# A change to a kernel

A Trainium2 kernel in Tile for eight cores. Each change is traced through the code before it is run; then its result is given, and at the end why.

## The inputs

From the reference program:

~~~python
kernel_name = 'mk_metaformer_d2_conv_nchw256_c907f2'
~~~

The reference program's inputs, by name, type and shape, before any split over the cores:

~~~text
x: bfloat16 [1, 256, 64, 64]
L0_conv_w_qkv: bfloat16 [768, 256]
L0_conv_w_proj: bfloat16 [256, 256]
L0_conv_temperature: bfloat16 [8, 1, 1]
L0_ffn_router_w: bfloat16 [8, 256]
L0_ffn_w1: bfloat16 [8, 256, 256]
L0_ffn_b1: bfloat16 [8, 256]
L0_ffn_w2: bfloat16 [8, 256, 256]
L0_ffn_b2: bfloat16 [8, 256]
L1_conv_theta_w: bfloat16 [128, 256]
L1_conv_theta_b: bfloat16 [128]
L1_conv_phi_w: bfloat16 [128, 256]
L1_conv_phi_b: bfloat16 [128]
L1_conv_g_w: bfloat16 [128, 256]
L1_conv_g_b: bfloat16 [128]
L1_conv_wz_w: bfloat16 [256, 128]
L1_conv_wz_b: bfloat16 [256]
L1_ffn_Wg: bfloat16 [256, 8]
L1_ffn_bg: bfloat16 [8]
L1_ffn_W1: bfloat16 [8, 256, 1024]
L1_ffn_b1: bfloat16 [8, 1024]
L1_ffn_W2: bfloat16 [8, 1024, 256]
L1_ffn_b2: bfloat16 [8, 256]
~~~

## The kernel

This version passes the check below. Parts that the changes do not touch are left out, as marked.

~~~python
import math
import concourse.bass as bass
import concourse.tile as tile
from concourse import mybir
from concourse.kernels.custom_comms.mesh import tile_mesh_allgather_device, tile_mesh_alltoall_device
F32 = mybir.dt.float32
BF = mybir.dt.bfloat16
ACT = mybir.ActivationFunctionType
ALU = mybir.AluOpType
AX = mybir.AxisListType
LOGIT_CAP = 32.0
GROUPS = [list(range(8))]
def input_shard_spec():
    return {"x": (None, None, ("core_a", "core_b", "hbm"), None)}
def kernel(tc, ins, outs):
    nc = tc.nc
    out = outs[0]
    xd = ins["x"][:, :, :, :].rearrange("a (k p) h w -> p (a k) (h w)", p=128)
    from contextlib import ExitStack
    with ExitStack() as es, ExitStack() as pa:
        const = es.enter_context(tc.sbuf_pool(name="const", bufs=1))
        wpool = es.enter_context(tc.sbuf_pool(name="wts", bufs=1))
# ... lines 23 to 30 left out
        xown = kq.tile([128, 2, 512], BF, name="xown")
        nc.sync.dma_start(out=xown[:], in_=xd)
        wq_n = st_.tile([128, 6, 256], BF, name="wq_n")
        wsrc = ins["L0_conv_w_qkv"][:, :].rearrange("(j p) c -> p j c", p=128)
        nc.scalar.dma_start(out=wq_n[:, 0:4], in_=wsrc[:, 0:4])
        temp = const.tile([128, 8], BF, name="temp")
        nc.sync.dma_start(out=temp[:], in_=ins["L0_conv_temperature"][:, :, :].rearrange("h a b -> (a b) h").to_broadcast([128, 8]))
        nc.scalar.dma_start(out=wq_n[:, 4:6], in_=wsrc[:, 4:6])
        wlate = kq.tile([128, 2, 256], BF, name="wlate")
        def nat(name, shape, src):
            t = wpool.tile(shape, BF, name=name)
            nc.sync.dma_start(out=t[:], in_=src)
            return t
# ... lines 44 to 59 left out
        ident = const.tile([128, 128], BF, name="ident")
# ... lines 61 to 63 left out
        qm = [kq.tile([128, 4, 512], BF, name=f"qm{i}") for i in range(2)]
        dummy = st_.tile([128, 512], BF, name="dummy")
        nc.vector.memset(dummy[:], 0.0)
        invn = const.tile([128, 1], BF, name="invn")
        nc.vector.memset(invn[:], 1.0 / 256.0)
        ones_row = const.tile([1, 128], BF, name="ones_row")
        nc.vector.memset(ones_row[:], 1.0)
        blk = const.tile([128, 4], BF, name="blk")
# ... lines 72 to 76 left out
        lnb = const.tile([128, 1], F32, name="lnb")
        nc.vector.memset(lnb[:], 18.0 * math.log(2.0))
        identd = const.tile([128, 2, 2, 64], BF, name="identd")
        identf = const.tile([128, 128], F32, name="identf")
        nc.gpsimd.tensor_copy(out=identf[:], in_=ident[:])
        tmx = const.tile([1, 2], F32, name="tmx")
# ... lines 83 to 86 left out
        big = const.tile([1, 1], mybir.dt.int32, name="big")
        nc.gpsimd.tensor_scalar(out=big[:], in0=tmx[:, 0:1], scalar1=LOGIT_CAP * LOGIT_CAP, scalar2=None, op0=ALU.is_gt)
        x0 = act.tile([128, 4, 256], BF, name="x0")
        projT = wpool.tile([128, 2, 256], BF, name="projT")
        routT = wpool.tile([128, 2, 8], F32, name="routT")
        thT_w = wpool.tile([128, 2, 128], BF, name="thT_w")
        phT_w = wpool.tile([128, 2, 128], BF, name="phT_w")
        gT_w = wpool.tile([128, 2, 128], BF, name="gT_w")
        wzT = wpool.tile([128, 256], BF, name="wzT")
        b1b = wpool.tile([128, 64], F32, name="b1b")
        b1a = wpool.tile([128, 16], F32, name="b1a")
        thbf = wpool.tile([128, 1], F32, name="thbf")
        phbf = wpool.tile([128, 1], F32, name="phbf")
        nc.gpsimd.tensor_copy(out=thbf[:], in_=thb[:])
        nc.gpsimd.tensor_copy(out=phbf[:], in_=phb[:])
        x2 = act.tile([128, 4, 256], F32, name="x2")
        cb0 = act.tile([128, 4, 8], F32, name="cb0")
        cbT0 = act.tile([8, 4, 128], BF, name="cbT0")
        thT0 = act.tile([128, 4, 2, 128], BF, name="thT0")
        aps = pa.enter_context(tc.psum_pool(name="aps", bufs=1))
        mps = pa.enter_context(tc.psum_pool(name="mps", bufs=1))
        sup = ExitStack()
        ups = sup.enter_context(tc.psum_pool(name="ups", bufs=1))
        def al_m(shape, dt):
            return mps.tile(shape, dt, name="m")
        kmine = [kq.tile([128, 256], BF, name=f"kmine{i}") for i in range(4)]
        qsend = [kq.tile([128, 8, 2, 32], BF, name=f"qsend{i}") for i in range(4)]
        vmine = kq.tile([128, 4, 4, 2, 33], BF, name="vmine")
        kall = [kq.tile([128, 8, 256], BF, name=f"kall{i}") for i in range(4)]
        qall = [kq.tile([128, 8, 64], BF, name=f"qall{i}") for i in range(4)]
        vall = [kq.tile([128, 8, 264], BF, name=f"vall{i}") for i in range(4)]
        nc.gpsimd.memset(vmine[:].rearrange("p a t h d -> p (a t h) d")[:, :, 32:33], 1.0)
        xsq = st_.tile([128, 2, 512], BF, name="xsq")
        wsum = kq.tile([128, 6], F32, name="wsum")
        wq_c = st_.tile([128, 6, 256], BF, name="wq_c")
        wTk = kq.tile([128, 2, 256], BF, name="wTk")
        wTv = st_.tile([128, 2, 256], BF, name="wTv")
        wTq = kq.tile([128, 2, 4, 128], BF, name="wTq")
        junk = st_.tile([128, 256], BF, name="junk")
        wslot = {2: "ua", 0: "ub", 4: "ue", 5: "uf", 3: "ue", 1: "ud"}
        def wmean(j, on_act):
            if on_act:
                nc.scalar.activation(out=junk[:], in_=wq_n[:, j], func=ACT.Copy, scale=1.0 / 256.0, accum_out=wsum[:, j:j + 1])
            else:
                nc.vector.tensor_reduce(out=wsum[:, j:j + 1], in_=wlate[:, j // 2] if j in (1, 3) else wq_n[:, j], axis=AX.X, op=ALU.add)
                nc.vector.tensor_scalar(out=wsum[:, j:j + 1], in0=wsum[:, j:j + 1], scalar1=1.0 / 256.0, scalar2=None, op0=ALU.mult)
        def wtrans(j, late=False):
# ... lines 134 to 136 left out
            pt = al_m(sh_, F32) if late else ups.tile(sh_, F32, name=wslot[j])
# ... lines 138 to 146 left out
            (nc.vector.tensor_copy if late else nc.scalar.copy)(out=dst, in_=pt[:])
        def late_qk():
            for j in (3, 1):
                wmean(j, False)
                yield
                yield True
                wtrans(j, True)
                yield True
        def stat_mm(i, sr):
            for tb in range(4):
                for k in range(2):
                    nc.tensor.matmul(out=st[:, i, tb:tb + 1], lhsT=sr[:, k, tb * 128:(tb + 1) * 128], rhs=invn[:],
                                     start=(k == 0), stop=(k == 1))
        mean = st_.tile([128, 2, 4], F32, name="mean")
        m2 = st_.tile([128, 4], F32, name="m2")
        var = st_.tile([128, 4], F32, name="var")
        veps = kq.tile([128, 6, 2, 2], F32, name="veps")
        lnv = st_.tile([128, 4], F32, name="lnv")
        rstd = st_.tile([128, 4], F32, name="rstd")
        def stats():
            nc.vector.tensor_copy(out=mean[:], in_=st[:])
            nc.vector.tensor_tensor(out=m2[:], in0=mean[:, 0], in1=mean[:, 0], op=ALU.mult)
            nc.vector.scalar_tensor_tensor(out=var[:], in0=mean[:, 1], scalar=1e-6, in1=m2[:], op0=ALU.add, op1=ALU.subtract)
            nc.vector.tensor_scalar(out=veps[:, 0:2], in0=var[:].rearrange("p (h t) -> p t h", h=2).unsqueeze(3).to_broadcast([128, 2, 2, 2]),
                                    scalar1=1e-24, scalar2=None, op0=ALU.mult)
            nc.vector.tensor_scalar(out=veps[:, 2:6].rearrange("p t a b -> p t (a b)"), in0=var[:].unsqueeze(2).to_broadcast([128, 4, 4]),
                                    scalar1=1e-24, scalar2=None, op0=ALU.mult)
        def qk_mm(p, i, o):
            if i == 0:
                for hf in range(2):
                    for k in range(2):
                        nc.tensor.matmul(out=o[64 * hf:64 * hf + 64], lhsT=wTk[:, k, 64 * p:64 * p + 64],
                                         rhs=xown[:, k, hf * 256:(hf + 1) * 256], start=(k == 0), stop=(k == 1))
            else:
                for k in range(2):
                    nc.tensor.matmul(out=o, lhsT=wTq[:, k, p], rhs=xown[:, k, (i - 1) * 256:i * 256], start=(k == 0), stop=(k == 1))
        def qk_ss(i, sq, ss):
            for t2 in range(2):
                nc.tensor.matmul(out=ss[:, 2 * i + t2], lhsT=sq[:, i, t2 * 128:(t2 + 1) * 128], rhs=blk[:], start=True, stop=True)
        def qk_floor(ss):
            ssc = prep.tile([128, 6, 4], F32, name="ssc")
            nc.vector.tensor_tensor(out=ssc[:], in0=ss, in1=veps[:].rearrange("p t a b -> p t (a b)"), op=ALU.max)
            return ssc
        def qk_ln(ssc):
            nc.scalar.activation(out=ssc[:], in_=ssc[:], func=ACT.Ln, scale=2.0 ** 36)
        def qk_exp(ssc):
            rn = prep.tile([128, 6, 4], F32, name="rnk")
            nc.scalar.activation(out=rn[:], in_=ssc[:], func=ACT.Exp, scale=-0.5, bias=lnb[:])
            return rn
        def qk_rnx(p, i, rn):
            rnx = prep.tile([128, 2, 4, 32], BF, name=f"rnx{i}")
            if i == 1:
                tq = temp[:, 2 * p:2 * p + 2].unsqueeze(1).to_broadcast([128, 8, 2])
                nc.vector.tensor_tensor(out=rn[:, 2:6].rearrange("p t (a h) -> p (t a) h", a=2),
                                        in0=rn[:, 2:6].rearrange("p t (a h) -> p (t a) h", a=2), in1=tq, op=ALU.mult)
            nc.vector.tensor_copy(out=rnx[:], in_=rn[:, 2 * i:2 * i + 2].unsqueeze(3).to_broadcast([128, 2, 4, 32]))
            return rnx
        def qk_bc(p, i, rnx, raw, o):
            for t2 in range(2):
                nc.tensor.matmul(out=o[:, t2 * 128:(t2 + 1) * 128], lhsT=rnx[:, t2].rearrange("p h d -> p (h d)"), rhs=ident[:], start=True, stop=True)
            if i == 0:
                nc.vector.tensor_tensor(out=kmine[p][:], in0=o, in1=raw[:, 0], op=ALU.mult)
            else:
                nc.vector.tensor_tensor(out=qsend[p][:, :, :, 16 * (i - 1):16 * i].rearrange("p r j g -> p g r j"),
                                        in0=o.rearrange("p (g r j) -> p g r j", r=8, j=2),
                                        in1=raw[:, i].rearrange("p (g r j) -> p g r j", r=8, j=2), op=ALU.mult)
        def ksend(p):
            tile_mesh_allgather_device(tc, kall[p][:], kmine[p][:], "R p f -> S p R f", replica_groups=GROUPS, stream=f"k{p}")
        def qsend_(p):
            tile_mesh_alltoall_device(tc, qall[p][:], qsend[p][:].rearrange("p r j g -> p r (j g)"), replica_groups=GROUPS, stream=f"q{p}")
        def vsend(p):
            tile_mesh_allgather_device(tc, vall[p][:], vmine[:, p].rearrange("p t h d -> p (t h d)"), "R p f -> S p R f",
                                       replica_groups=GROUPS, stream=f"v{p}")
        def qmask(p):
            for rg in range(4):
                nc.vector.tensor_copy(out=qm[p % 2][32 * rg:32 * rg + 32, rg].rearrange("p (j s g) -> p j s g", j=2, s=8),
                                      in_=qall[p][32 * rg:32 * rg + 32].rearrange("p s (j g) -> p j s g", j=2))
        def qk_gen(p):
            sq = prep.tile([128, 3, 256], BF, name="ksq")
            raw = prep.tile([128, 3, 256], BF, name="kraw")
            for i in range(3):
                o = al_m([128, 256], F32)
                qk_mm(p, i, o[:])
                nc.vector.tensor_copy(out=raw[:, i], in_=o[:])
                nc.vector.tensor_tensor(out=sq[:, i], in0=raw[:, i], in1=raw[:, i], op=ALU.mult)
                yield i < 2
            yield True
            ss = al_m([128, 6, 4], F32)
            for i in range(3):
                qk_ss(i, sq, ss)
            ssc = qk_floor(ss[:])
            yield
            yield
            qk_ln(ssc)
            yield
            rn = qk_exp(ssc)
            yield
            rx = [qk_rnx(p, i, rn) for i in range(3)]
            yield
            yield True
            for i in range(3):
                o = al_m([128, 256], F32)
                qk_bc(p, i, rx[i], raw, o[:])
                if i == 0:
                    ksend(p)
                yield i < 2
            qsend_(p)
            vsend(p)
        def tr(dst, srcs, n=128):
            pt = al_m([128, len(srcs), n], BF)
            for i, s_ in enumerate(srcs):
                nc.tensor.transpose(out=pt[:, i], in_=s_, identity=ident[:n, :n])
            nc.vector.tensor_copy(out=dst, in_=pt[:])
        def late_weights():
            for j in range(2):
                tr(projT[:, :, j * 128:(j + 1) * 128], [wp_n[:, j, k * 128:(k + 1) * 128] for k in range(2)])
                yield True
            tr(routT[:], [rt_n[:, k * 128:(k + 1) * 128] for k in range(2)], n=8)
            yield True
            tr(b1a[:].unsqueeze(1), [b1a_n[:]], n=16)
            yield True
            for p in range(4):
                pt = al_m([128, 2, 128], BF)
                for j in range(2):
                    for k in range(2):
                        nc.tensor.transpose(out=pt[64 * j:64 * j + 64, k], in_=xown[:, k, j * 256 + p * 64:j * 256 + p * 64 + 64],
                                            identity=ident[:])
                nc.vector.tensor_copy(out=x0[:, p].rearrange("p (k c) -> p k c", k=2), in_=pt[:])
                yield True
            for d, s_ in ((thT_w, th_n), (phT_w, ph_n), (gT_w, g_n)):
                tr(d[:], [s_[:, k * 128:(k + 1) * 128] for k in range(2)])
                yield True
            tr(wzT[:].rearrange("p (j c) -> p j c", j=2), [wz_n[:, j] for j in range(2)])
            yield True
            tr(b1b[:].unsqueeze(1), [b1b_n[:]], n=64)
        with tc.manual_schedule(engines={mybir.EngineType.PE, mybir.EngineType.Activation, mybir.EngineType.DVE}):
            nc.scalar.preload_act_table_set("natural_log_exp_and_others")
            dm = ups.tile([128, 512], F32, name="ud")
# ... lines 285 to 295 left out
            sq0 = prep.tile([128, 3, 256], BF, name="ksq")
            raw0 = prep.tile([128, 3, 256], BF, name="kraw")
            ss0 = al_m([128, 6, 4], F32)
            kr = ups.tile([128, 256], F32, name="uc")
            qr = ups.tile([128, 2, 256], F32, name="ud")
# ... lines 301 to 320 left out
            kb = ups.tile([128, 256], F32, name="ua")
            qk_bc(0, 0, rx0[0], raw0, kb[:])
            ksend(0)
            qb_ = ups.tile([128, 2, 256], F32, name="ub")
# ... lines 325 to 335 left out
            for t2 in range(2):
                vp = (ups if t2 else aps).tile([128, 2, 256], F32, name="uc" if t2 else "av")
# ... lines 338 to 340 left out
                        nc.tensor.matmul(out=vp[:, i], lhsT=xown[:, k, tb * 128:(tb + 1) * 128], rhs=wTv[:, k],
                                         start=(k == 0), stop=(k == 1))
                for i in range(2):
                    tb = t2 * 2 + i
                    nc.scalar.activation(out=vmine[:, :, tb, :, 0:32], in_=vp[:, i].rearrange("p (a h d) -> p a h d", a=4, h=2),
                                         func=ACT.Copy, scale=rstd[:, tb:tb + 1])
            vsend(0)
        sup.close()
        sps = pa.enter_context(tc.psum_pool(name="sps", bufs=3))
        w1a = wpool.tile([128, 8, 2, 256], BF, name="w1a")
        w2a = wpool.tile([128, 8, 2, 256], BF, name="w2a")
        w1b = wpool.tile([128, 8, 2, 1024], BF, name="w1b")
        w2b = wpool.tile([128, 8, 8, 256], BF, name="w2b")
        for w in (w1a, w2a, w1b, w2b):
            nc.gpsimd.tensor_copy(out=w[0:1, :, 0, 0], in_=vall[0][0:1, :, 0])
        nc.gpsimd.tensor_copy(out=wlate[0:1, :, 0:4], in_=vall[0][0:1, 0:2, 0:4])
        nc.sync.dma_start(out=wlate[:], in_=wsrc[:, 1:4:2])
        nc.sync.dma_start(out=w1a[:], in_=ins["L0_ffn_w1"][:, :, :].rearrange("e (k p) h -> p e k h", p=128))
        nc.sync.dma_start(out=w2a[:], in_=ins["L0_ffn_w2"][:, :, :].rearrange("e (k p) h -> p e k h", p=128))
        w1s = ins["L1_ffn_W1"][:, :, :].rearrange("e (k p) h -> p e k h", p=128)
        w2s = ins["L1_ffn_W2"][:, :, :].rearrange("e (k p) h -> p e k h", p=128)
        for e in range(8):
            nc.sync.dma_start(out=w1b[:, e], in_=w1s[:, e])
            nc.sync.dma_start(out=w2b[:, e], in_=w2s[:, e])
        sst.close()
        hc = es.enter_context(tc.sbuf_pool(name="hc", bufs=1))
        cbB = [hc.tile([128, 8, 128], BF, name=f"cbB{p}") for p in range(3)]
        hpre = [hc.tile([128, 16, 128], BF, name=f"hpre{p}") for p in range(3)]
        attn = [act.tile([128, 4, 64], BF, name=f"attn{p}") for p in range(4)]
        def gating(lg, cb, full, tanh):
            n = lg.shape[1]
            lgs = bp.tile([128, n, 8], F32, name="lgs")
            nc.vector.tensor_copy(out=lgs[:], in_=lg)
            m8 = bp.tile([128, n, 8], F32, name="m8")
            for tb in range(n):
                nc.vector.max(out=m8[:, tb], in_=lgs[:, tb])
            d = bp.tile([128, n, 8], F32, name="d_")
            if tanh:
                hm = bp.tile([128, n, 1], F32, name="hm")
                nc.vector.tensor_tensor(out=hm[:], in0=m8[:, :, 0:1], in1=m8[:, :, 1:2], op=ALU.add)
                nc.vector.scalar_tensor_tensor(out=d[:], in0=hm[:].to_broadcast([128, n, 8]), scalar=-0.5, in1=lgs[:], op0=ALU.mult, op1=ALU.add)
            else:
                nc.vector.tensor_tensor(out=d[:], in0=lgs[:], in1=m8[:, :, 0:1].to_broadcast([128, n, 8]), op=ALU.subtract)
            mk = bp.tile([128, n, 8], F32, name="mk")
            nc.vector.tensor_tensor(out=mk[:], in0=lgs[:], in1=m8[:, :, 1:2].to_broadcast([128, n, 8]), op=ALU.is_ge)
            yield
            yield
            ex = bp.tile([128, n, 8], F32, name="ex")
            nc.scalar.activation(out=ex[:], in_=d[:], func=ACT.Tanh if tanh else ACT.Exp)
            yield
            if tanh:
                nc.vector.tensor_scalar(out=ex[:], in0=ex[:], scalar1=0.5, scalar2=0.5, op0=ALU.mult, op1=ALU.add)
                if not full:
                    nc.vector.tensor_tensor(out=cb, in0=mk[:], in1=ex[:], op=ALU.mult)
                    return
            nc.vector.tensor_tensor(out=mk[:], in0=mk[:], in1=ex[:], op=ALU.mult)
            sm = bp.tile([128, n], F32, name="sm")
            nc.vector.tensor_reduce(out=sm[:], in_=mk[:], axis=AX.X, op=ALU.add)
            if tanh:
                nc.vector.tensor_scalar(out=sm[:], in0=sm[:], scalar1=1e-12, scalar2=None, op0=ALU.max)
            else:
                z = bp.tile([128, n], F32, name="z")
                nc.vector.tensor_reduce(out=z[:], in_=ex[:], axis=AX.X, op=ALU.add)
                nc.vector.scalar_tensor_tensor(out=sm[:], in0=z[:], scalar=1e-12, in1=sm[:], op0=ALU.mult, op1=ALU.max)
            rs = bp.tile([128, n, 1], F32, name="rs")
            nc.vector.reciprocal(out=rs[:, :, 0], in_=sm[:])
            nc.vector.tensor_tensor(out=cb, in0=mk[:], in1=rs[:].to_broadcast([128, n, 8]), op=ALU.mult)
        def ln_stats(src, mv):
            bst = bp.tile([128, 6], F32, name="bnst")
            nc.vector.bn_stats(out=bst[:], in_=src)
            nc.vector.bn_aggr(out=mv, in_=bst[:])
        def ln_rstd(rstd_, mv, eps):
            ve = bp.tile([128, 4, 1], F32, name="lnve")
            n = rstd_.shape[1]
            nc.vector.tensor_scalar(out=ve[:, 0:n], in0=mv[:, :, 1:2], scalar1=eps, scalar2=None, op0=ALU.add)
            yield
            yield
            nc.scalar.activation(out=ve[:, 0:n], in_=ve[:, 0:n], func=ACT.Ln)
            yield
            nc.scalar.activation(out=rstd_, in_=ve[:, 0:n], func=ACT.Exp, scale=-0.5)
            yield
        def run_to(g_, n):
            for _ in range(n):
                next(g_)
        def run(g_):
            for _ in g_:
                pass
        def block_front(p, al):
            pr = al([128, 256], F32)
            for j in range(2):
                for kk in range(2):
                    nc.tensor.matmul(out=pr[64 * j:64 * j + 64], lhsT=attn[p][:, 2 * j + kk], rhs=projT[:, kk], start=(kk == 0), stop=(kk == 1))
            x1 = bp.tile([128, 256], F32, name="x1")
            nc.vector.tensor_tensor(out=x1[:], in0=pr[:], in1=x0[:, p], op=ALU.add)
            mv = bp.tile([128, 1, 2], F32, name="mv")
            ln_stats(x1[:], mv[:, 0])
            rs_ = bp.tile([128, 1, 1], F32, name="lnr")
            yield from ln_rstd(rs_[:], mv[:], 1e-5)
            th = bp.tile([128, 256], F32, name="th")
            nc.vector.tensor_scalar(out=th[:], in0=x1[:], scalar1=mv[:, 0, 0:1], scalar2=rs_[:, 0], op0=ALU.subtract, op1=ALU.mult)
            nc.gpsimd.tensor_tensor(out=x2[:, p], in0=x1[:], in1=th[:], op=ALU.add)
            yield True
            tp = al([128, 2, 128], F32)
            t32 = bp.tile([128, 2, 128], F32, name="t32")
            for k in range(2):
                nc.tensor.transpose(out=tp[:, k], in_=th[:, k * 128:(k + 1) * 128], identity=identf[:])
                if k == 0:
                    yield True
            nc.vector.tensor_copy(out=thT0[:, p], in_=tp[:])
            nc.vector.tensor_copy(out=t32[:], in_=tp[:])
            yield
            yield True
            lg = al([128, 1, 8], F32)
            for k in range(2):
                nc.tensor.matmul(out=lg[:, 0], lhsT=t32[:, k], rhs=routT[:, k], start=(k == 0), stop=(k == 1))
            yield from gating(lg[:], cb0[:, p:p + 1], True, p == 3)
            yield
        def block_h(p, al, direct):
            for g in range(4 if direct else 8):
                n = 4 if direct else 2
                hp_ = al([128, n, 128], F32)
                for i in range(n):
                    em = n * g + i
                    e, m = em // 2, em % 2
                    for k in range(2):
                        nc.tensor.matmul(out=hp_[:, i], lhsT=w1a[:, e, k, m * 128:(m + 1) * 128], rhs=thT0[:, p, k], start=(k == 0), stop=(k == 1))
                nc.vector.tensor_tensor(out=hpre[p][:, n * g:n * g + n], in0=hp_[:],
                                        in1=b1a[:, n * g:n * g + n].unsqueeze(2).to_broadcast([128, n, 128]), op=ALU.add)
                yield True
        def block_cb(p, al):
            cbx = bp.tile([128, 8, 128], BF, name="cbx")
            nc.vector.tensor_copy(out=cbx[:], in_=cb0[:, p].unsqueeze(2).to_broadcast([128, 8, 128]))
            yield True
            for q in range(4):
                cp = al([128, 2, 128], F32)
                for i in range(2):
                    nc.tensor.matmul(out=cp[:, i], lhsT=cbx[:, 2 * q + i], rhs=ident[:], start=True, stop=True)
                nc.vector.tensor_copy(out=cbB[p][:, 2 * q:2 * q + 2], in_=cp[:])
                yield True
            ct = al([8, 128], F32)
            nc.tensor.transpose(out=ct[:], in_=cb0[:, p], identity=identf[:])
            nc.vector.tensor_copy(out=cbT0[:, p], in_=ct[:])
            yield True
        def block_in_attention(p):
            yield from block_front(p, al_m)
            queue.append(block_h(p, al_m, False))
            queue.append(block_cb(p, al_m))
        def block_y(p, al, act_done):
            hv = hpre[p][:].rearrange("p (e m) t -> p e m t", m=2)
            if not act_done:
                nc.scalar.activation(out=hpre[p][:], in_=hpre[p][:], func=ACT.Gelu)
            yield
            for m in range(2):
                nc.vector.tensor_tensor(out=hv[:, :, m], in0=hv[:, :, m], in1=cbB[p][:], op=ALU.mult)
            y = al([128, 256], F32)
            nc.tensor.matmul(out=y[:], lhsT=cbT0[:, p], rhs=b2a[:], start=True, stop=False)
            for em in range(16):
                nc.tensor.matmul(out=y[:], lhsT=hpre[p][:, em], rhs=w2a[:, em // 2, em % 2], start=False, stop=(em == 15))
            nc.vector.tensor_tensor(out=x2[:, p], in0=y[:], in1=x2[:, p], op=ALU.add)
        units = [(p, r, t2, hf, hh) for p in range(4) for r in range(8) for t2 in range(2) for hf in range(2) for hh in range(2)]
        batches = [units[u:u + 2] for u in range(0, len(units), 2)]
        avs = {}
        queue = [qk_gen(1), late_qk(), late_weights(), qk_gen(2), qk_gen(3)]
        uses_pe = {}
        def emit_s(b):
            us = batches[b]
            s = sps.tile([128, 2, 512], F32, name="s")
            for x_, (p, r, t2, hf, hh) in enumerate(us):
                rg = 64 * hf + 32 * hh
                if r + t2 + rg == 0:
                    qmask(p)
                nc.tensor.matmul(out=s[:, x_], lhsT=kall[p][:, r, t2 * 128:(t2 + 1) * 128], rhs=qm[p % 2][:, rg // 32], start=True, stop=True)
            pt = pp.tile([128, 2, 512], BF, name="p")
            nc.scalar.activation(out=pt[:, 0:len(us)], in_=s[:, 0:len(us)], func=ACT.Exp)
            return pt
        def emit_av(b, pt):
            for x_, (p, r, t2, hf, hh) in enumerate(batches[b]):
                first = r + t2 + hf + hh == 0
                if first:
                    avs[0] = aps.tile([128, 2, 4, 33], F32, name="av")
                av = avs[0]
                last = r == 7 and t2 + hf == 2
                vv = vall[p][:, r].rearrange("p (t h d) -> p t h d", t=4, h=2)[:, hf * 2 + t2, hh]
                for qb in range(4):
                    nc.tensor.matmul(out=av[:, hh, qb], lhsT=pt[:, x_, qb * 128:(qb + 1) * 128], rhs=vv,
                                     start=(first and qb == 0), stop=last, skip_group_check=True)
                if last and hh == 1:
                    rc = bp.tile([128, 2, 4], F32, name="rc")
                    nc.vector.reciprocal(out=rc[:], in_=av[:, :, :, 32])
                    for h2 in range(2):
                        nc.vector.tensor_tensor(out=attn[p][:, :, h2 * 32:(h2 + 1) * 32], in0=av[:, h2, :, 0:32],
                                                in1=rc[:, h2].unsqueeze(2).to_broadcast([128, 4, 32]), op=ALU.mult)
                    if p < 3:
                        queue.append(block_in_attention(p))
        with tc.manual_schedule(engines={mybir.EngineType.PE, mybir.EngineType.Activation}):
            ptiles = {b: emit_s(b) for b in range(3)}
            for b in range(len(batches)):
                if b + 3 < len(batches):
                    ptiles[b + 3] = emit_s(b + 3)
                emit_av(b, ptiles.pop(b))
                busy = False
                for g_ in queue[0:2]:
                    pe = uses_pe.get(g_, True)
                    if pe and busy:
                        continue
                    busy |= pe
                    r_ = next(g_, "end")
                    if r_ == "end":
                        queue.remove(g_)
                    uses_pe[g_] = bool(r_)
            while queue:
                run(queue.pop(0))
        def guarded_attention():
            for p in range(4):
                qmask(p)
                qp = qm[p % 2]
                av = aps.tile([128, 2, 4, 33], F32, name="av")
                for hh in range(2):
                    nmb = bp.tile([128, 4], BF, name="g_nmb")
                    for qb in range(4):
                        mx = bp.tile([128, 8], F32, name="g_mx")
                        for hf in range(2):
                            for r in range(0, 8, 4):
                                s = sps.tile([128, 2, 512], F32, name="s")
                                for i in range(2):
                                    nc.tensor.matmul(out=s[:, i], lhsT=qp[:, 2 * hf + hh, qb * 128:(qb + 1) * 128],
                                                     rhs=kall[p][:, r + 2 * i:r + 2 * i + 2].rearrange("p r t -> p (r t)"), start=True, stop=True)
                                c = 2 * hf + r // 4
                                nc.vector.tensor_reduce(out=mx[:, c:c + 1], in_=s[:].rearrange("p a b -> p (a b)"), axis=AX.X, op=ALU.max)
                        nc.vector.tensor_reduce(out=nmb[:, qb:qb + 1], in_=mx[:, 0:4], axis=AX.X, op=ALU.max, negate=True)
                    nrow = bp.tile([1, 512], BF, name="g_nrow")
                    np_ = al_m([1, 512], F32)
                    for qb in range(4):
                        nc.tensor.matmul(out=np_[:, qb * 128:(qb + 1) * 128], lhsT=nmb[:, qb:qb + 1], rhs=ident[:], start=True, stop=True)
                    nc.vector.tensor_copy(out=nrow[:], in_=np_[:])
                    for u in range(32):
                        r, t2, hf = u // 4, (u // 2) % 2, u % 2
                        if hf == 0:
                            s = sps.tile([128, 2, 512], F32, name="s")
                            pt = pp.tile([128, 2, 512], BF, name="p")
                        nc.tensor.matmul(out=s[:, hf], lhsT=kall[p][:, r, t2 * 128:(t2 + 1) * 128], rhs=qp[:, 2 * hf + hh], start=True, stop=False)
                        nc.tensor.matmul(out=s[:, hf], lhsT=ones_row[:], rhs=nrow[:], start=False, stop=True)
                        if hf == 0:
                            continue
                        nc.scalar.activation(out=pt[:], in_=s[:], func=ACT.Exp)
                        vv = vall[p][:, r].rearrange("p (t h d) -> p t h d", t=4, h=2)
                        for hf in range(2):
                            for qb in range(4):
                                nc.tensor.matmul(out=av[:, hh, qb], lhsT=pt[:, hf, qb * 128:(qb + 1) * 128], rhs=vv[:, hf * 2 + t2, hh],
                                                 start=(hh == 0 and u == 1 and hf == 0 and qb == 0), stop=(u == 31 and hf == 1), skip_group_check=True)
                rc = bp.tile([128, 2, 4], F32, name="rc")
                nc.vector.reciprocal(out=rc[:], in_=av[:, :, :, 32])
                for h2 in range(2):
                    nc.vector.tensor_tensor(out=attn[p][:, :, h2 * 32:(h2 + 1) * 32], in0=av[:, h2, :, 0:32],
                                            in1=rc[:, h2].unsqueeze(2).to_broadcast([128, 4, 32]), op=ALU.mult)
                if p < 3:
                    for g_ in (block_front(p, al_m), block_h(p, al_m, False), block_cb(p, al_m)):
                        run(g_)
        need_max = nc.values_load(big[0:1, 0:1], min_val=0, max_val=1)
        with tc.If(need_max > 0):
            guarded_attention()
        pa.close()
        with ExitStack() as pb:
            ps = pb.enter_context(tc.psum_pool(name="ps", bufs=4))
            hp = pb.enter_context(tc.psum_pool(name="hp", bufs=4))
            hbs = ExitStack()
            hb = hbs.enter_context(tc.sbuf_pool(name="hb", bufs=2, side="right"))
            the_p = hbs.enter_context(tc.sbuf_pool(name="the_p", bufs=3, side="right"))
            cvs = ExitStack()
            cv = cvs.enter_context(tc.sbuf_pool(name="cv", bufs=1, side="right"))
            t1 = pb.enter_context(tc.sbuf_pool(name="t1", bufs=1))
            cbB.append(cv.tile([128, 8, 128], BF, name="cbB3"))
            hpre.append(cv.tile([128, 16, 128], BF, name="hpre3"))
            def al_p(shape, dt):
                return ps.tile(shape, dt, name="ps")
            def al_h(shape, dt):
                return hp.tile(shape, dt, name="h")
            def to_ch(dst, src, dt, idn, pool, also=None):
                for k in range(2):
                    pt = pool([128, 4, 2, 64], dt)
                    for p in range(4):
                        nc.tensor.transpose(out=pt[:, p].rearrange("p j i -> p (j i)"), in_=src[:, p, k * 128:(k + 1) * 128], identity=idn)
                    for i, d in enumerate([dst] if also is None else [dst, also]):
                        dv = d[:, k].rearrange("p (j b i) -> p j b i", j=2, b=4)
                        (nc.vector.tensor_copy if i == 0 else nc.scalar.copy)(out=dv, in_=pt[:].rearrange("p b j i -> p j b i"))
            mhalf = t1.tile([128, 1], F32, name="mhalf")
            nc.gpsimd.memset(mhalf[:], -0.5)
            iota = t1.tile([128, 1024], mybir.dt.float16, name="iota")
            tri = t1.tile([128, 128], BF, name="tri")
            ones_sq = t1.tile([128, 128], BF, name="ones_sq")
            iota_i = cv.tile([128, 1024], mybir.dt.int32, name="iota_i")
# ... lines 632 to 634 left out
            wgf = t1.tile([128, 2, 8], F32, name="wgf")
            nc.gpsimd.tensor_copy(out=wgf[:], in_=wg[:])
            wgc = t1.tile([128, 2, 8], F32, name="wgc")
            nc.gpsimd.affine_select(out=tri[:], in_=ones_sq[:], compare_op=ALU.is_gt, fill=0.0, base=0, pattern=[[1, 128]], channel_multiplier=-1)
            with tc.manual_schedule(engines={mybir.EngineType.Activation, mybir.EngineType.PE, mybir.EngineType.DVE}):
                for p in range(3):
                    nc.scalar.activation(out=hpre[p][:], in_=hpre[p][:], func=ACT.Gelu)
                def hmul(p, m):
                    hv = hpre[p][:].rearrange("p (e m) t -> p e m t", m=2)
                    nc.vector.tensor_tensor(out=hv[:, :, m], in0=hv[:, :, m], in1=cbB[p][:], op=ALU.mult)
                mv4 = t1.tile([128, 4, 2], F32, name="mv4")
                def y_mm(p):
                    y = ps.tile([128, 256], F32, name="ps")
                    nc.tensor.matmul(out=y[:], lhsT=cbT0[:, p], rhs=b2a[:], start=True, stop=False)
                    for m in range(2):
                        for e in range(8):
                            nc.tensor.matmul(out=y[:], lhsT=hpre[p][:, 2 * e + m], rhs=w2a[:, e, m], start=False, stop=(m == 1 and e == 7))
                    return y
                def y_add(p, y):
                    nc.vector.tensor_tensor(out=x2[:, p], in0=y[:], in1=x2[:, p], op=ALU.add)
                    ln_stats(x2[:, p], mv4[:, p])
                def h3(g):
                    hp_ = al_h([128, 4, 128], F32)
                    for i in range(4):
                        em = 4 * g + i
                        for k in range(2):
                            nc.tensor.matmul(out=hp_[:, i], lhsT=w1a[:, em // 2, k, (em % 2) * 128:(em % 2 + 1) * 128], rhs=thT0[:, 3, k],
                                             start=(k == 0), stop=(k == 1))
                    for i in range(4):
                        nc.scalar.activation(out=hpre[3][:, 4 * g + i], in_=hp_[:, i], func=ACT.Gelu, bias=b1a[:, 4 * g + i:4 * g + i + 1])
# ... lines 665 to 671 left out
                x1 = bp.tile([128, 256], F32, name="x1")
                nc.vector.tensor_tensor(out=x1[:], in0=pr[:], in1=x0[:, 3], op=ALU.add)
                mv = bp.tile([128, 1, 2], F32, name="mv")
                ln_stats(x1[:], mv[:, 0])
                ve = bp.tile([128, 1], F32, name="ve3")
                nc.vector.tensor_scalar(out=ve[:], in0=mv[:, 0, 1:2], scalar1=1e-5, scalar2=None, op0=ALU.add)
                rs_ = bp.tile([128, 1], F32, name="rs3")
# ... lines 679 to 681 left out
                th3 = bp.tile([128, 256], F32, name="th")
# ... lines 683 to 685 left out
                t32 = bp.tile([128, 2, 128], F32, name="t32")
# ... lines 687 to 703 left out
                cbx = bp.tile([128, 8, 128], BF, name="cbx")
# ... lines 705 to 720 left out
                rs4 = t1.tile([128, 4, 1], F32, name="rs4")
                xhb = cv.tile([128, 4, 256], BF, name="xhb")
                xhT = cv.tile([128, 2, 512], BF, name="xhT")
                px = t1.tile([128, 2, 2, 2, 64], BF, name="px")
                xp = t1.tile([128, 2, 2, 2, 32], BF, name="xp")
                def xh(h):
                    run(ln_rstd(rs4[:, 2 * h:2 * h + 2], mv4[:, 2 * h:2 * h + 2], 1e-6))
                    for p in (2 * h, 2 * h + 1):
                        nc.vector.tensor_scalar(out=xhb[:, p], in0=x2[:, p], scalar1=mv4[:, p, 0:1], scalar2=rs4[:, p], op0=ALU.subtract, op1=ALU.mult)
                def pool_half(h):
                    for k in range(2):
                        pt = al_p([128, 2, 2, 64], BF)
                        for i in range(2):
                            nc.tensor.transpose(out=pt[:, i].rearrange("p j i -> p (j i)"), in_=xhb[:, 2 * h + i, k * 128:(k + 1) * 128], identity=ident[:])
                        (nc.scalar.copy if k else nc.vector.tensor_copy)(
                            out=xhT[:, k].rearrange("p (j b i) -> p j b i", j=2, b=4)[:, :, 2 * h:2 * h + 2], in_=pt[:].rearrange("p b j i -> p j b i"))
                    xv = xhT[:].rearrange("p k (j b w two) -> p k j b w two", j=2, b=2, two=2)
                    for j in range(2):
                        nc.vector.tensor_tensor(out=px[:, :, j, h], in0=xv[:, :, j, h, :, 0], in1=xv[:, :, j, h, :, 1], op=ALU.max)
                    nc.vector.tensor_tensor(out=xp[:, :, :, h], in0=px[:, :, :, h, 0:32], in1=px[:, :, :, h, 32:64], op=ALU.max)
# ... lines 741 to 746 left out
                mine = t1.tile([128, 256], BF, name="mine")
                xpf = xp[:].rearrange("p k j h w -> p k (j h w)")
                pph = [ps.tile([128, 128], F32, name="ps") for _ in range(2)]
# ... lines 750 to 755 left out
                every = cv.tile([128, 8, 128], BF, name="every")
                gall = cv.tile([128, 8, 128], BF, name="gall")
                tile_mesh_allgather_device(tc, every[:], mine[:, 0:128], "R p f -> S p R f", replica_groups=GROUPS, stream="ph")
                tsend = t1.tile([128, 8, 64], BF, name="tsend")
                tp = ps.tile([128, 512], F32, name="ps")
# ... lines 761 to 764 left out
                tq = t1.tile([128, 8, 64], BF, name="tq")
# ... lines 766 to 769 left out
                x4 = t1.tile([128, 4, 256], F32, name="x4")
                rsp = t1.tile([128, 4, 2], F32, name="rsp")
# ... lines 772 to 776 left out
                cm = ps.tile([128, 8], F32, name="ps")
# ... lines 778 to 781 left out
                def hi_lo(name, src, shape):
                    t = t1.tile([128, 2] + shape, BF, name=name)
                    nc.vector.tensor_copy(out=t[:, 0], in_=src)
                    nc.vector.tensor_tensor(out=t[:, 1], in0=src, in1=t[:, 0], op=ALU.subtract)
                    return t
                wgx = hi_lo("wgx", wgc[:], [2, 8])
                cw = ps.tile([128, 8], F32, name="ps")
# ... lines 789 to 792 left out
                g1 = cv.tile([128, 8, 129], BF, name="g1")
                nc.gpsimd.memset(g1[:, :, 128:129], 1.0)
                nc.gpsimd.tensor_copy(out=g1[:, :, 0:128], in_=gall[:])
                x4T = t1.tile([128, 4, 2, 128], F32, name="x4T")
                lga = t1.tile([128, 4, 8], F32, name="lga")
                def x4_t(p):
                    pt = ps.tile([128, 2, 128], F32, name="ps")
                    for k in range(2):
                        nc.tensor.transpose(out=pt[:, k], in_=x4[:, p, k * 128:(k + 1) * 128], identity=identf[:])
                    nc.scalar.copy(out=x4T[:, p], in_=pt[:])
                def logit(p):
                    lg = ps.tile([128, 8], F32, name="ps")
                    for k in range(2):
                        nc.tensor.matmul(out=lg[:], lhsT=x4T[:, p, k], rhs=wgc[:, k], start=(k == 0), stop=(k == 1))
                    nc.scalar.copy(out=lga[:, p], in_=lg[:])
                nmx = t1.tile([128, 4, 3], F32, name="nmx")
                m2t = t1.tile([128, 4, 128], BF, name="m2t")
                prow, pTs = {}, {}
                def scores(tb):
                    prow[tb] = cv.tile([128, 8, 128], BF, name=f"prow{tb % 2}")
                    sm = []
                    for i in range(2):
                        sm.append(hp.tile([128, 512], F32, name="h"))
                        for r in range(4):
                            nc.tensor.matmul(out=sm[i][:, r * 128:(r + 1) * 128], lhsT=tqv[:, tb], rhs=every[:, i * 4 + r], start=True, stop=True)
                        nc.vector.tensor_reduce(out=nmx[:, tb, i:i + 1], in_=sm[i][:], axis=AX.X, op=ALU.max, negate=True)
                    nc.vector.tensor_tensor(out=nmx[:, tb, 2:3], in0=nmx[:, tb, 0:1], in1=nmx[:, tb, 1:2], op=ALU.min)
                    for i in range(2):
                        nc.scalar.activation(out=prow[tb][:, 4 * i:4 * i + 4], in_=sm[i][:].rearrange("p (r t) -> p r t", r=4), func=ACT.Exp,
                                             bias=nmx[:, tb, 2:3])
                def turn(tb):
                    pTs[tb] = cv.tile([128, 8, 128], BF, name=f"pT{tb % 2}")
                    for i in range(2):
                        pt = ps.tile([128, 4, 128], BF, name="ps")
                        for r in range(4):
                            nc.tensor.transpose(out=pt[:, r], in_=prow[tb][:, 4 * i + r], identity=ident[:])
                        (nc.vector.tensor_copy if i else nc.scalar.copy)(out=pTs[tb][:, 4 * i:4 * i + 4], in_=pt[:])
                def weigh(tb):
                    a2 = ps.tile([128, 129], F32, name="ps")
                    for r in range(8):
                        nc.tensor.matmul(out=a2[:], lhsT=pTs[tb][:, r], rhs=g1[:, r], start=(r == 0), stop=(r == 7))
                    rc2 = small.tile([128, 1], F32, name="rc2")
                    nc.vector.reciprocal(out=rc2[:], in_=a2[:, 128:129])
                    nc.vector.tensor_scalar(out=m2t[:, tb], in0=a2[:, 0:128], scalar1=rc2[:], scalar2=None, op0=ALU.mult)
# ... lines 837 to 858 left out
            thS = f2.tile([128, 2, 1536], BF, name="thS")
            yS = f2.tile([128, 2, 1536], BF, name="yS")
            nc.gpsimd.memset(thS[:, :, 1024:1536], 0.0)
            sel = f2.tile([128, 4, 1024], BF, name="sel")
            cbT = t1.tile([8, 512], BF, name="cbT")
            wselT = f2.tile([128, 8, 512], BF, name="wselT")
            yR = hpre[0][:].rearrange("p (b k) c -> p b k c", k=2)
            x5T = [t1.tile([128, 2, 256], BF, name=f"x5T{i}") for i in range(2)]
            cb = t1.tile([128, 4, 8], F32, name="cb")
            sc = t1.tile([128, 4, 16], F32, name="sc")
            nc.gpsimd.memset(sc[:], 0.0)
            mv5 = t1.tile([128, 4, 2], F32, name="mv5")
            rs5 = t1.tile([128, 4, 1], F32, name="rs5")
            lgs = t1.tile([128, 4, 8], F32, name="lgs1")
            m8 = t1.tile([128, 4, 8], F32, name="m81")
            mkb = t1.tile([128, 4, 8], BF, name="mkb")
            PE_, ACT_, DVE_ = mybir.EngineType.PE, mybir.EngineType.Activation, mybir.EngineType.DVE
            with tc.manual_schedule(engines={PE_, ACT_, DVE_}):
                bst5 = t1.tile([128, 4, 6], F32, name="bst5")
                pz = [ps.tile([128, 256], F32, name="ps") for _ in range(4)]
                lgb = hp.tile([128, 4, 8], F32, name="h")
# ... lines 880 to 895 left out
                nmr = t1.tile([128, 4, 1], F32, name="nmr")
# ... lines 897 to 904 left out
                rk = ps.tile([128, 5, 8], F32, name="ps")
# ... lines 906 to 911 left out
                wu = hp.tile([128, 512], F32, name="h")
                for i in range(11):
                    nc.tensor.matmul(out=wu[:], lhsT=ident[:], rhs=w2b[:, 0, 0:2].rearrange("p a c -> p (a c)"), start=True, stop=True)
                hm = t1.tile([128, 4, 1], F32, name="hm1")
                nc.vector.tensor_tensor(out=hm[:], in0=m8[:, :, 0:1], in1=m8[:, :, 1:2], op=ALU.add)
                dd = t1.tile([128, 4, 8], F32, name="dd1")
# ... lines 918 to 922 left out
                pos = t1.tile([128, 4, 8], F32, name="pos")
# ... lines 924 to 926 left out
                p8 = t1.tile([128, 4, 8], F32, name="p8")
                for p in range(4):
                    nc.vector.max(out=p8[:, p], in_=pos[:, p])
                cnt = t1.tile([1, 16], mybir.dt.int32, name="cnt")
# ... lines 931 to 934 left out
                def load_co(e, engines):
                    return nc.values_load(cnt[0:1, e:e + 1], engines=engines, min_val=1, max_val=512, skip_runtime_bounds_check_because=why)
                def load_of(e):
                    of[e] = nc.values_load(cnt[0:1, 8 + e:9 + e], engines=[DVE_], min_val=0, max_val=1024, skip_runtime_bounds_check_because=why)
# ... lines 939 to 941 left out
                gp = [ps.tile([128, 512], F32, name="ps") for _ in range(4)]
                for p in range(4):
                    s1, s2 = [the_p.tile([128, 1024], BF, name="the") if p == 1 else hb.tile([128, 1024], BF, name=f"wa{i}") for i in range(2)]
# ... lines 945 to 957 left out
                w12 = t1.tile([128, 4, 2], F32, name="w12")
                def weights():
                    nc.vector.tensor_scalar(out=dd[:], in0=dd[:], scalar1=0.5, scalar2=0.5, op0=ALU.mult, op1=ALU.add)
                    nc.vector.tensor_tensor(out=cb[:], in0=dd[:], in1=mkb[:], op=ALU.mult)
                    eq = t1.tile([128, 4, 8], F32, name="eq")
                    nc.vector.tensor_tensor(out=eq[:], in0=pos[:], in1=p8[:, :, 0:1].to_broadcast([128, 4, 8]), op=ALU.is_equal)
                    nc.vector.tensor_tensor(out=eq[:], in0=eq[:], in1=cb[:], op=ALU.mult)
                    nc.vector.tensor_reduce(out=w12[:, :, 0], in_=eq[:], axis=AX.X, op=ALU.add)
                    nc.vector.tensor_scalar(out=w12[:, :, 1], in0=w12[:, :, 0], scalar1=-1.0, scalar2=1.0, op0=ALU.mult, op1=ALU.add)
                def wsel(p):
                    a = [hb.tile([128, 1024], BF, name=f"wa{i}") for i in range(2)]
                    for i in range(2):
                        nc.vector.tensor_scalar(out=a[i][:], in0=iota[:], scalar1=p8[:, p, i:i + 1], scalar2=w12[:, p, i:i + 1],
                                                op0=ALU.is_equal, op1=ALU.mult)
                    nc.gpsimd.tensor_tensor(out=sel[:, p], in0=a[0][:], in1=a[1][:], op=ALU.add)
                def wsel_t(b):
                    pt = ps.tile([128, 4, 2, 64], BF, name="ps")
                    for p in range(4):
                        nc.tensor.transpose(out=pt[:, p].rearrange("p j i -> p (j i)"), in_=sel[:, p, b * 128:(b + 1) * 128], identity=ident[:])
                    nc.vector.tensor_copy(out=wselT[:, b].rearrange("p (j b i) -> p j b i", j=2, b=4), in_=pt[:].rearrange("p b j i -> p j b i"))
                def cb_t():
                    pt = ps.tile([8, 4, 2, 64], F32, name="ps")
                    for p in range(4):
                        nc.tensor.transpose(out=pt[:, p].rearrange("p j i -> p (j i)"), in_=cb[:, p], identity=identf[:])
                    nc.vector.tensor_copy(out=cbT[:].rearrange("p (j b i) -> p j b i", j=2, b=4), in_=pt[:].rearrange("p b j i -> p j b i"))
# ... lines 983 to 985 left out
                def fetch(e):
                    if e == 0:
                        the[0] = thS[:, :, 0:512]
                        return
                    load_of(e)
                    the[e] = the_p.tile([128, 2, 512], BF, name="the")
                    nc.vector.tensor_copy(out=the[e][:], in_=thS[:, :, bass.ds(of[e], 512)])
                def shapes(e):
                    rp, ra, rv = [q_.shape_register(8 + e) for q_ in (nc.tensor, nc.scalar, nc.vector)]
                    nc.tensor.move_shape([rp], [[(1, cp_[e])]])
                    nc.scalar.move_shape([ra], [[(1, co[e])]])
                    nc.vector.move_shape([rv], [[(1, load_co(e, [DVE_]))]])
                    return rp, ra, rv
                regs = {}
                def up(e, m):
                    if m == 0:
                        regs[e] = shapes(e)
                        hT[e] = hb.tile([128, 8, 512], BF, name="hT")
                    rp, ra, _ = regs[e]
                    h = hp.tile([128, 512], F32, name="h")
                    for k in range(2):
                        nc.tensor.matmul(out=h[:].shape_from_register(rp), lhsT=w1b[:, e, k, m * 128:(m + 1) * 128],
                                         rhs=the[e][:, k].shape_from_register(rp), start=(k == 0), stop=(k == 1))
                    nc.scalar.activation(out=hT[e][:, m].shape_from_register(ra), in_=h[:].shape_from_register(ra), func=ACT.Gelu,
                                         bias=b1b[:, e * 8 + m:e * 8 + m + 1])
                def down(e, k):
                    rp, _, rv = regs[e]
                    y = ps.tile([128, 512], F32, name="ps")
                    for m in range(8):
                        nc.tensor.matmul(out=y[:].shape_from_register(rp), lhsT=w2b[:, e, m, k * 128:(k + 1) * 128],
                                         rhs=hT[e][:, m].shape_from_register(rp), start=(m == 0), stop=(m == 7))
                        if m % 2:
                            yield
                    nc.vector.tensor_copy(out=yst[e % 2][:, k].shape_from_register(rv), in_=y[:].shape_from_register(rv))
                    if k == 1:
                        nc.vector.tensor_copy(out=yS[:, :, bass.ds(of[e], 512)] if e else yS[:, :, 0:512], in_=yst[e % 2])
                def y_t(q):
                    for i in range(2):
                        pt = ps.tile([128, 2, 2, 128], BF, name="ps")
                        c = 4 * q + 2 * i
                        for b in range(2):
                            for k in range(2):
                                nc.tensor.transpose(out=pt[:, b, k], in_=yS[:, k, (c + b) * 128:(c + b + 1) * 128], identity=ident[:])
                        (nc.scalar.copy if i else nc.vector.tensor_copy)(out=yR[:, c:c + 2], in_=pt[:])
                acc = []
                def combine(t2, q):
                    if q == 0:
                        acc.append(hp.tile([128, 2, 256], F32, name="h"))
# ... lines 1034 to 1081 left out
            for t2 in range(2):
                fin = fp_.tile([128, 8, 512], BF, name=f"fin{t2}")
# ... lines 1084 to 1090 left out
~~~

## The check

Each version is built for the chip and then run in the instruction-level simulator with its race detector on. The run must end, and the outputs must be finite and agree with the reference within bounds. A version can fail by a data race, a semaphore race, a deadlock, NaN or inf, wrong values, a read of memory that it has not written, or a refusal by the build. The simulator fills memory that was never written with NaN and refuses most reads of bytes that still belong to an earlier tile. Tile gives a tile its slot at its first write; tiles of one tag take their slots in the order in which the code first writes them, while other ready work may be reordered; a deadlock over slots is found when the kernel is built. The race detector takes semaphore waits and drains, with what follows from them, as order. Queue order serves between TensorE's matmuls and transposes, except in the row-tile case below; on another engine it does not order a compute instruction's write after an earlier compute instruction's read, whatever the distance. It also counts as data races, when nothing orders them, two engines on one PSUM bank and 32-partition quadrant, reads included; two matmuls from different row tiles of one tiling mode into one bank and quadrant; and two Pool instructions in which different Q7 cores both read or both write the same 16 partitions, the cores being counted from each operand's start partition. A wait on an engine's compute instruction covers its earlier compute instructions. Most reads of SBUF or PSUM bytes last written under another tensor's name are refused, padding included.

## Change 1, to the kernel above

~~~diff
--- before.py
+++ after.py
@@ -500,7 +500,10 @@
         units = [(p, r, t2, hf, hh) for p in range(4) for r in range(8) for t2 in range(2) for hf in range(2) for hh in range(2)]
         batches = [units[u:u + 2] for u in range(0, len(units), 2)]
         avs = {}
-        queue = [qk_gen(1), late_qk(), late_weights(), qk_gen(2), qk_gen(3)]
+        def in_turn(*gens):
+            for g_ in gens:
+                yield from g_
+        queue = [qk_gen(1), late_weights(), in_turn(late_qk(), qk_gen(2), qk_gen(3))]
         uses_pe = {}
         def emit_s(b):
             us = batches[b]
~~~

### Trace

1. The only hunk defines `in_turn`, a chaining generator, and rewrites `queue`. The old list was qk_gen(1), late_qk, late_weights, qk_gen(2), qk_gen(3). The new one is A = qk_gen(1), C = late_weights(), F = in_turn(late_qk, qk_gen(2), qk_gen(3)). No shape or index changes. What moves is the order of PE work on the PSUM tag "m" (`mps`, `bufs=1`) and the times when kall/qall/vall 1 to 3 are sent.

2. Rules of the loop. Each batch advances `queue[0:2]`. A generator whose last yield was True counts as PE, and is skipped in position 1 if position 0 was PE. The first call counts as PE.
Calls of qk_gen: c1, c2, c3 PE; c4 not; c5 PE; c6 to c10 not; c11, c12, c13 PE; c14 (the last sends) not. late_qk has 6 yields and late_weights 12, plus a last PE call.

3. Run by hand from b=0. A1 to A3 take b0 to b2. C1 goes at b3, A5 at b4, C2 to C6 at b5 to b9, A11 to A13 at b10 to b12. At b13 A14 ends and C7 runs. C8 to C13 take b14 to b19. F is then alone in front: F1 at b20, and F call n at b=19+n.
The join falls through, since `yield from g_` ends without yielding: F7 is the end of late_qk plus c1 of qk_gen(2). F20 is c14 of qk_gen(2) plus c1 of qk_gen(3). F33 is the last call.

4. Are the sends early enough? `emit_s(b + 3)` first reads kall[1] at b=29, kall[2] at b=61, kall[3] at b=93. The sends of pair 1 end at b13, of pair 2 at b39 and of pair 3 at b52. All come before the reads. `wtrans` is partly left out, but late_qk still precedes qk_gen(2) in the chain. This closes by `for g_ in gens: yield from g_`.

5. Are projT, routT, b1a and x0 written before block_front? `queue.append(block_in_attention(p))` first runs at b=31, and C ended at b19. Closed.

6. Does the single slot "m" survive the interleaving? Most segments open and drain it within one call, for example `qk_mm(p, i, o[:])` followed by the copy to `raw`. One does not: block_front has
`nc.tensor.transpose(out=tp[:, k], ...)` with `if k == 0: yield True`.
So tp is first written in one call and finished and copied in the next. Nothing else may open "m" between them.

7. Calls of G = block_in_attention(0): G1 PE (pr), G2 to G5 not PE, G6 PE (tp, k=0), G7 PE (tp, k=1, then the copies). From b31 the queue is [F, G]:
b31: F12 (c6), G1. b32: F13, G2. b33: F14, G3. b34: F15, G4. b35: F16 (c10), G5, which yields True.
b36 to b38: F17 to F19 (c11 to c13) are PE; G6 is skipped.
b39: F20 carries the flag False from `yield i < 2` at i=2, so `busy` stays False although it also runs c1 of qk_gen(3). That o is drained. Then G6 runs, and tp takes the slot.
b40: F21 is c2 of qk_gen(3), flag True. It calls `o = al_m([128, 256], F32)` and its matmuls write o. G7 is skipped because `busy` is set.
b41: F22 (c3) opens another o. b42: F23 (c4) is not PE and G7 runs at last.

8. Can PE still reach G7? The block is under `tc.manual_schedule` with PE in its engines, so PE keeps code order. The o matmul of b40 needs the slot held by tp. tp is released only after `thT0` and `t32` are copied from it, which need the k=1 transpose of b42, behind that matmul on PE. With `bufs=1` there is no second slot. The cycle closes.

9. Did the old queue meet this? There, D = qk_gen(2) started at b26 and E = qk_gen(3) filled D's free batches from b29. D14 came at b39. E11 to E13 took b40 to b42, and at b43 E14 ended while G1 ran. From b44 G stood alone in front, so G6 and G7 followed each other. The hazard is new.

10. Weighing: the send times and weight order hold; the slot cycle depends only on fixed Python counts, so it is met on every schedule. The forecast is a slot deadlock, found when the kernel is built, between tp of block_front(0) and o of qk_gen(3).

Verdict before the run: it deadlocks (chance of passing: 4 in 100).

### Result

The version deadlocked.

~~~text
concourse.bass_interp.DeadlockException: Deadlock detected!
Tile m_1268 (needed by I-1269, InstMatmult from kernel.py::182) is waiting for a slot of tag 'm' (without tag= or offset=, a tile's tag is its name) of pool 'mps' (bufs=1); all of that tag's slots are held by m_1252.
If the tiles on a line above must be live at the same time, raise bufs= for their tag or give some of them another tag.
Core 0, ins I-1270, InstMatmult from kernel.py::182 deadlocked waiting for instruction I-1269, InstMatmult from kernel.py::182 to start in instruction I-1270
Core 0, ins I-1271, InstTensorCopy from kernel.py::230 deadlocked waiting for instruction I-1270, InstMatmult from kernel.py::182 to complete in instruction I-1271
Core 0, ins I-1272, InstTensorTensor from kernel.py::231 deadlocked waiting for instruction I-1271, InstTensorCopy from kernel.py::230 to complete in instruction I-1272
Core 0, ins I-1274, InstMatmult from kernel.py::515 deadlocked waiting for instruction I-1270, InstMatmult from kernel.py::182 to start in instruction I-1274
Core 0, ins I-1275, InstMatmult from kernel.py::515 deadlocked waiting for instruction I-1274, InstMatmult from kernel.py::515 to start in instruction I-1275
Core 0, ins I-1277, InstActivation from kernel.py::517 deadlocked waiting for instruction I-1275, InstMatmult from kernel.py::515 to complete in instruction I-1277
Core 0, ins I-1277, InstActivation from kernel.py::517 deadlocked waiting for instruction I-1274, InstMatmult from kernel.py::515 to complete in instruction I-1277
Core 0, ins I-1278, InstMatmult from kernel.py::528 deadlocked waiting for instruction I-1275, InstMatmult from kernel.py::515 to start in instruction I-1278
Core 0, ins I-1279, InstMatmult from kernel.py::528 deadlocked waiting for instruction I-1278, InstMatmult from kernel.py::528 to start in instruction I-1279
Core 0, ins I-1280, InstMatmult from kernel.py::528 deadlocked waiting for instruction I-1278, Inst
~~~

## Trying a fix

Steps 6 to 8 found this fault: the holder m_1252 is tp of block_front(0), and m_1268 is the o that I-1269 at kernel.py::182, in `qk_mm`, needs for qk_gen(3). The `if k == 0: yield True` must go, so that no tile of tag 'm' stays open across a yield.

~~~diff
--- before.py
+++ after.py
@@ -445,6 +445,4 @@
             for k in range(2):
                 nc.tensor.transpose(out=tp[:, k], in_=th[:, k * 128:(k + 1) * 128], identity=identf[:])
-                if k == 0:
-                    yield True
             nc.vector.tensor_copy(out=thT0[:, p], in_=tp[:])
             nc.vector.tensor_copy(out=t32[:], in_=tp[:])
~~~

Both transposes and both copies of tp now fall in one call, at b39, so PE reaches the k=1 transpose before any other matmul needs slot "m". The chain in front keeps its times: pair 3 is still sent at b52, before b93. Block 0 ends at b46, and its block_h and block_cb finish by about b65. A left-out `run_to` that counts the yields of block_front would shift; that is the main risk, and a small one. Chance of passing: 90 in 100.

The patched version passed the check.

The run confirms that with both transposes in one call no slot cycle is left; it was not run on a chip. The patch cures the fault and keeps `in_turn` and the new queue. It gives up the score and value matmuls between the two transposes. "must go" is too strong: two tiles, each copied before its own yield, would also leave none open. Whatever calls `run_to` in the left-out lines did not break the check, and no other printed place holds tag "m" across a yield.

## Why change 1 failed

Work that the release of a tile in a one-slot tag still needs must not stand, on an in-order engine, behind the first write of the next tile of that tag. The rule follows from `bufs=1` on `mps` and from PE in `manual_schedule`; the flag of the previous yield does not enforce it. Before the change only the queue order protected `block_front`: the block stood alone in front when it opened `tp`, so its next call followed at once.

The trace in hindsight. Steps 6 to 8 decided it: a tile held across `yield True`, a skipped call, and PE in code order. The recount agrees: F12 at b31, F20 with `tp` at b39, F21 with `o` at b40, and the block's next call at b42.

Step 1 is too wide where it says that the send times of pairs 1 to 3 move. By the same count pair 1 ends its sends at b13 and pair 2 at b39 in both queues; only pair 3 moves, from b43 to b52.

Step 9's count for the old queue also holds: qk_gen(3) ends at b43, and the two calls then follow alone.

Step 4 rested in part on `wtrans`, partly left out, and said so. The failing build could not show its send times. The patched version leaves the calls of F where they were and passed, which agrees with step 4 but does not measure the batches.

To carry over. When generators that share a one-slot tag are requeued, list each tile that stays open across a yield, and run the queue by hand to see whether another generator can open that tag in between, with work that the tile's release needs left behind that opening on an in-order engine.
